# A change to a kernel

A Trainium2 kernel in raw Bass. Each change is traced through the code before it is run; then its result is given, and at the end why.

## The inputs

From the reference program:

~~~python
kernel_name = 'mk_xattn_seq_d1_seqx_r4_9a088f'
~~~

The reference program's inputs, by name, type and shape:

~~~text
x: float32 [2, 1024, 256]
ctx_768: float32 [2, 64, 192]
L0_xattn_ln1_g: float32 [256]
L0_xattn_ln1_b: float32 [256]
L0_xattn_ln2_g: float32 [256]
L0_xattn_ln2_b: float32 [256]
L0_xattn_ln3_g: float32 [256]
L0_xattn_ln3_b: float32 [256]
L0_xattn_sa_wq: float32 [256, 1024]
L0_xattn_sa_wk: float32 [256, 1024]
L0_xattn_sa_wv: float32 [256, 1024]
L0_xattn_sa_wo: float32 [1024, 256]
L0_xattn_sa_bo: float32 [256]
L0_xattn_ca_wq: float32 [256, 1024]
L0_xattn_ca_wk: float32 [192, 1024]
L0_xattn_ca_wv: float32 [192, 1024]
L0_xattn_ca_wo: float32 [1024, 256]
L0_xattn_ca_bo: float32 [256]
L0_xattn_ff_w1: float32 [256, 2048]
L0_xattn_ff_b1: float32 [2048]
L0_xattn_ff_w2: float32 [1024, 256]
L0_xattn_ff_b2: float32 [256]
~~~

## The kernel

This version passes the check below. Parts that the changes do not touch are left out, as marked.

~~~python
from contextlib import ExitStack
import concourse.bass as bass
from concourse import mybir
F32 = mybir.dt.float32
F32R = mybir.dt.float32r
ALU = mybir.AluOpType
ACT = mybir.ActivationFunctionType
AX = mybir.AxisListType.X
ds = bass.ds
P = 128
BANK = 512
EPS = 1e-5
def build_block(nc, x, cond, ln1_g, ln1_b, ln2_g, ln2_b, ln3_g, ln3_b, sa_wq, sa_wk, sa_wv, sa_wo, sa_bo,
                ca_wq, ca_wk, ca_wv, ca_wo, ca_bo, ff_w1, ff_b1, ff_w2, ff_b2, out):
    B, S, D = x.shape
# ... lines 16 to 20 left out
    NP = NH // 2
    NT = S // P
    KD = D // P
    NF = FF // P
    UP = 4
    NU = NP * UP
    UT = 4
# ... lines 28 to 30 left out
    with ExitStack() as ctx:
        def sb(name, shape, dt=F32):
            return ctx.enter_context(nc.sbuf_tensor(name, shape, dt))
        def sem(name):
            return ctx.enter_context(nc.semaphore(name))
        X = sb("X", [P, NT, D])
        hT = [sb("hT_hi", [P, KD, S], F32R), sb("hT_lo", [P, KD, S], F32R)]
        PR = sb("PR", [P, 2, UT, S])
# ... lines 39 to 51 left out
        ident = sb("ident", [P, P])
        bias_row = sb("bias_row", [P, 3, D])
        gb = sb("gb", [P, 3, 2, KD])
# ... lines 55 to 58 left out
        st = sb("st", [P, NT, 6])
        mv = sb("mv", [P, NT, 2])
        sd = sb("sd", [P, NT])
        rs = sb("rs", [P, NT])
# ... lines 63 to 69 left out
        VW_d = nc.dram_tensor("scratch_vw", [2, B, P, NP, D], F32, kind="Internal").ap()
        V_d = nc.dram_tensor("scratch_v", [NH, P, NT, P], F32, kind="Internal").ap()
        SC = [ctx.enter_context(nc.psum_tensor(f"SC{i}", [P, 2 * BANK], F32)) for i in range(2)]
        TP = [ctx.enter_context(nc.psum_tensor(f"TP{i}", [P, BANK], F32)) for i in range(2)]
        PV = ctx.enter_context(nc.psum_tensor("PV", [P, BANK], F32))
        MISC = ctx.enter_context(nc.psum_tensor("MISC", [P, BANK], F32))
        prf = PR[:, :, :, :].rearrange("p a b n -> p (a b) n")
        z = PR[:, 0, 0:2, :].rearrange("p a n -> p (a n)").rearrange("p (t d) -> p t d", d=D)
        h32 = PR[:, 0, 2:4, :]
        wk_a, wk_b, wv_a, wv_b = prf[:, 0, :], prf[0:DC - P, 1, :], prf[:, 2, :], prf[0:DC - P, 3, :]
        kblk = prf[:, 4:6, :].rearrange("p a n -> p (a n)").rearrange("p (n b c) -> p n b c", n=NP, b=B)
        vblk = prf[:, 6:8, :].rearrange("p a n -> p (a n)").rearrange("p (n b c) -> p n b c", n=NP, b=B)
# ... lines 82 to 96 stand in the diff
        m_m = sem("m_m"); m_vw = sem("m_vw")
        waited = sem("waited")
        p_id = sem("p_id"); p_blk = sem("p_blk")
        p_w = sem("p_w"); p_wo = [sem("p_wo0"), sem("p_wo1")]; p_f = sem("p_f"); p_wh = sem("p_wh")
        p_xb = sem("p_xb"); p_cn = sem("p_cn")
        s_pre = sem("s_pre"); d_pre = sem("d_pre"); a_pre = sem("a_pre")
        d_st = sem("d_st"); d_mv = sem("d_mv"); a_sd = sem("a_sd"); d_rs = sem("d_rs"); d_z = sem("d_z")
        s_tr = sem("s_tr"); d_h = sem("d_h"); a_hh = sem("a_hh"); d_hl = sem("d_hl")
        s_sc = sem("s_sc"); d_max = sem("d_max"); a_exp = sem("a_exp"); d_rd = sem("d_rd")
        s_pt = sem("s_pt"); a_ph = sem("a_ph"); d_pl = sem("d_pl"); s_pv = sem("s_pv")
        a_oh = sem("a_oh"); d_ol = sem("d_ol"); s_op = sem("s_op"); d_x = sem("d_x")
        s_qkv = sem("s_qkv"); a_qkv = sem("a_qkv"); d_qkv = sem("d_qkv")
        p_wv = sem("p_wv"); s_v = sem("s_v"); a_v = sem("a_v"); d_v = sem("d_v"); m_vst = [sem(f"m_vst{i}") for i in range(4)]
        s_cs = sem("s_cs"); d_cm = sem("d_cm"); d_cs = sem("d_cs"); a_ce = sem("a_ce")
        d_csum = sem("d_csum"); d_cr = sem("d_cr"); s_ct = sem("s_ct"); a_ch = sem("a_ch"); d_cl = sem("d_cl")
        s_co = sem("s_co"); d_cx = sem("d_cx")
        s_ff = sem("s_ff"); a_g = sem("a_g"); d_u = sem("d_u"); a_uh = sem("a_uh"); d_ul = sem("d_ul")
        s_w2 = sem("s_w2"); d_fx = sem("d_fx")
# ... lines 115 to 118 left out
        def wait_apart(eng, signal, value):
            eng.wait_ge(signal, value)
            eng.sem_inc(waited, 1)
        block = ctx.enter_context(nc.Block())
        @block.sync
        def _(sp):
            def move(to, of, signal):
                sp.dma_start(to.bitcast(F32), of.bitcast(F32)).then_inc(signal, 16)
            def load_w(p):
                for m, w in enumerate((sa_wq, sa_wk)):
                    sp.dma_start(w_raw[:, m, :, :], w.rearrange("(k p) n -> p k n", p=P)[:, :, ds(p * P, P)])\
                      .then_inc(m_w, 16)
            def load_wo(h, p):
                for half in range(2):
                    sp.dma_start(wo_raw[h][64 * half:64 * half + 64, :], sa_wo[ds(p * P + 64 * h, 64), :])\
                      .then_inc(m_wo[h], 16)
            def place_q(h, half, signal):
                r, cols = slice(64 * h, 64 * h + 64), slice(half * BANK, (half + 1) * BANK)
                move(QKS[0:64, 3 * h, cols], QKT[r, 0, cols], signal)
                move(QKS[64:128, 3 * h, cols], QKT[r, 1, cols], signal)
            def place_k(h):
                r = slice(64 * h, 64 * h + 64)
                move(QKS[0:64, 3 * h + 1:3 * h + 3, :], QKT[r, 2:4, :], m_qk[h])
                move(QKS[64:128, 3 * h + 1:3 * h + 3, :], QKT[r, 2:4, :], m_qk[h])
# ... lines 143 to 148 stand in the diff
            sp.dma_start(X[:, :, :], ca_wo.rearrange("(n p) d -> p n d", p=P)).then_inc(m_cao, 16)
            for i, v in enumerate((sa_bo, ca_bo, ff_b2)):
                sp.dma_start(bias_row[:, i, :], v.rearrange("(a n) -> a n", a=1).broadcast_to([P, D])).then_inc(m_cst, 16)
            with nc.allow_non_contiguous_dma(reason="small vectors by feature"):
                for i, (g_, b_) in enumerate(((ln1_g, ln1_b), (ln2_g, ln2_b), (ln3_g, ln3_b))):
                    sp.dma_start(gb[:, i, 0, :], g_.rearrange("(k p) -> p k", p=P)).then_inc(m_cst, 16)
                    sp.dma_start(gb[:, i, 1, :], b_.rearrange("(k p) -> p k", p=P)).then_inc(m_cst, 16)
                sp.dma_start(b1[:, :], ff_b1.rearrange("(k p) -> p k", p=P)).then_inc(m_cst, 16)
            sp.wait_ge(s_pre, 3)
            sp.dma_start(caq, ca_wq.rearrange("(k p) n -> p k n", p=P)).then_inc(m_caq, 16)
            load_w(0)
            load_wo(0, 0)
# ... lines 161 to 166 stand in the diff
                        for bb in range(B):
                            move(M_d[l, bb, :, i // 4, 256 * (i % 4):256 * (i % 4) + 256]
                                 .rearrange("p (n c) -> p n c", n=2), src[:, bb], m_scr[i % NPT])
# ... lines 170 to 178 stand in the diff
                        wait_apart(sp, p_w, g + 2)
                        load_w_next(p)
                    if not first:
                        wait_apart(sp, s_pv, NT * U0)
                        load_v(1, p)
                    wait_apart(sp, p_wo[1], g + 1)
                    load_wo_next(1, p)
                    wait_apart(sp, p_wo[0], g + 1)
# ... lines 187 to 189 left out
                    wait_apart(sp, d_qkv, NQ * (g + 1) + 3)
                    wait_apart(sp, s_sc, UT * (U0 + 2))
                    place_k(0)
                    place_q(0, 0, m_qk[0])
                    wait_apart(sp, d_qkv, NQ * (g + 1) + 4)
                    place_q(0, 1, m_q1[0])
                    wait_apart(sp, s_sc, UT * (U0 + 4))
# ... lines 197 to 199 left out
                    wait_apart(sp, s_pv, NT * (U0 + 2))
# ... lines 201 to 207 left out
                wait_apart(sp, d_qkv, NQ * (b * NP) + NQ)
# ... lines 209 to 211 left out
                for i in range(NV):
                    wait_apart(sp, d_v, b * NV + i + 1)
                    move(V_d[8 * (i % 2):8 * (i % 2) + 8, :, i // 2, :].rearrange("h p c -> p h c"), vstage[i % 4], m_vst[i % 4])
                for i in range(4):
                    wait_apart(sp, m_vst[i], 16 * (NV // 4) * (b + 1))
# ... lines 217 to 221 left out
                wait_apart(sp, p_w, b * NP + 1)
                load_w(1)
                moves(0, True, False)
                with sp.Fori(1, NP - 2) as p:
# ... lines 226 to 228 left out
                for i in range(NPT):
                    sp.wait_ge(m_scr[i], 64 * (16 // NPT))
                for h in range(2):
                    wait_apart(sp, m_qk[h], 64 * (b + 1) * NP)
                    wait_apart(sp, m_q1[h], 32 * (b + 1) * NP)
                for l in range(2):
                    move(Mx[l], M_d[l, ds(b, 1)].rearrange("a p k n -> p (a k) n"), m_m)
# ... lines 236 to 246 stand in the diff
                nc.gpsimd.tensor_copy(hi, raw).then_inc(p_wh, 1)
                pool.wait_ge(p_wh, count)
                return nc.gpsimd.tensor_tensor(lo, raw, hi.bitcast(F32), ALU.subtract)
            nc.gpsimd.memset(ident[:, :], 0.0).then_inc(p_id, 1)
            pool.wait_ge(p_id, 1)
            nc.gpsimd.affine_select(out=ident[:, :], in_=ident[:, :], compare_op=ALU.not_equal, fill=1.0,
# ... lines 253 to 257 left out
            def load_chunk(c):
                stage = f_raw[:, c % 2, :]
                if c < 4:
                    dma = pool.dma_start(stage, sa_wv[P * (c // 2):P * (c // 2 + 1), BANK * (c % 2):BANK * (c % 2 + 1)])
                elif c < 12:
                    k, n = (c - 4) // 4, (c - 4) % 4
                    dma = pool.dma_start(stage, ff_w1[P * k:P * (k + 1), BANK * n:BANK * (n + 1)])
                else:
                    dma = pool.dma_start(stage.rearrange("p (f d) -> p f d", d=D),
                                         ff_w2[2 * P * (c - 12):2 * P * (c - 11), :].rearrange("(f p) d -> p f d", p=P))
                dma.then_inc(m_f[c % 2], 16)
            def chunk(l, c):
                if c < 4:
                    return WV[l][:, c // 2, BANK * (c % 2):BANK * (c % 2 + 1)]
                if c < 12:
                    return W1[l][:, (c - 4) // 4, BANK * ((c - 4) % 4):BANK * ((c - 4) % 4 + 1)]
                return W2[l][:, 2 * (c - 12):2 * (c - 11), :].rearrange("p f d -> p (f d)")
            load_chunk(0)
            for c in range(CHUNKS):
# ... lines 277 to 280 left out
                pool.wait_ge(m_f[c % 2], 16 * (c // 2 + 1))
                done = split(f_raw[:, c % 2, :], chunk(0, c), chunk(1, c), 2 + c)
# ... lines 283 to 294 stand in the diff
                    if not (isinstance(p, int) and p == 0):
                        wait_apart(pool, s_op, 2 * UP * g - 4 * (1 - h))
                    else:
                        wait_apart(pool, d_z, NT * (3 * b + 1))
                    split(wo_raw[h][:, :], wo_s[h][0][:, :], wo_s[h][1][:, :], count).then_inc(p_wo[h], 1)
                def split_w(p, count):
                    g = b * NP + p
                    pool.wait_ge(m_w, 32 * (g + 1))
                    wait_apart(pool, s_qkv, NQ * g)
# ... lines 304 to 310 stand in the diff
                with pool.Fori(1, NP - 1) as p:
                    split_wo(0, p, base + 3 * p + 1)
                    split_w(p + 1, base + 3 * p + 2)
                    split_wo(1, p, base + 3 * p + 3)
                split_wo(0, NP - 1, base + 3 * (NP - 1) + 1)
                split_wo(1, NP - 1, base + 3 * (NP - 1) + 2)
# ... lines 317 to 330 stand in the diff
                        .then_inc(m_f[c % 2], 16)
                    wait_apart(pool, m_f[c % 2], 16 * (CHUNKS // 2 + 2 * b + c // 2 + 1))
                    split(f_raw[:, c % 2, :], chunk(0, c), chunk(1, c), base + 3 * NP + 1 + c).then_inc(p_f, 1)
        @block.tensor
        def _(pe):
            mm = nc.tensor.matmul
            pe.wait_ge(p_id, 2)
            pe.wait_ge(m_cnd, 16)
            nc.tensor.transpose(MISC[:, 0:P], cnd[:, 0:P], ident[:, :])
            nc.tensor.transpose(MISC[0:DC - P, P:2 * P], cnd[:, P:DC], ident[:, :]).then_inc(s_pre, 1)
            pe.wait_ge(d_pre, 1)
            pe.wait_ge(m_kv, 64)
            for m, (wa, wb) in enumerate(((wk_a, wk_b), (wv_a, wv_b))):
                for q in range(2):
                    for n in range(4 * q, 4 * q + 4):
                        o = SC[m][:, n * P:(n + 1) * P]
                        mm(o, wa[:, n * P:(n + 1) * P], cndT[:, 0, :], start=True, stop=False)
                        last = mm(o, wb[:, n * P:(n + 1) * P], cndT[0:DC - P, 1, :], start=False, stop=True)
                    last.then_inc(s_pre, 1)
            pe.wait_ge(m_caq, 16)
            for i in range(4):
                bank = (TP[0], TP[1], PV, MISC)[i]
                for n in (2 * i, 2 * i + 1):
                    for k in range(KD):
                        c = (n % 2) * D + k * P
                        last = nc.tensor.transpose(bank[:, c:c + P], caq[:, k, n * P:(n + 1) * P], ident[:, :])
                last.then_inc(s_pre, 1)
            pe.wait_ge(d_pre, 9)
            for i in range(16):
                bank = SC[i // 2 % 2][:, BANK * (i % 2):BANK * (i % 2 + 1)]
# ... lines 361 to 364 left out
                for a in range(2):
                    o = bank[:, 256 * a:256 * a + 256]
                    if i < 8:
                        k, n = i // 4, 2 * (i % 4) + a
                        last = mm(o, wqT[:, n, k * P:(k + 1) * P], kblk[:, n, :, :], start=True, stop=True)
# ... lines 370 to 382 stand in the diff
                    kind, half = PROJ[n]
                    m = "qk".index(kind)
                    for c, (l, r) in enumerate(TERMS):
                        for k in range(KD):
                            last = mm(bank[:, :], w_s[l][:, m, k, :], hT[r][:, k, half * BANK:(half + 1) * BANK],
                                      start=(c == 0 and k == 0), stop=(c == 2 and k == KD - 1))
                    last.then_inc(s_qkv, 1)
                def scores(tau):
                    h, qt = tau // 8 % 2, tau % 8
                    for half in range(2):
                        for l in range(2):
                            last = mm(SC[tau % 2][:, half * BANK:(half + 1) * BANK], QKS[:, 3 * h, qt * P:(qt + 1) * P],
                                      QKS[:, 3 * h + 1 + l, half * BANK:(half + 1) * BANK], start=(l == 0), stop=(l == 1))
                    last.then_inc(s_sc, 1)
                def attend(U, s, j):
                    h = s // 2
                    pe.wait_ge(d_pl, NT * U + j + 1)
                    for l in range(2):
                        last = mm(PV[:, :], VS[h][:, j, :], PT[l][:, j % NPT, :], start=(j == 0 and l == 0),
                                  stop=(j == NT - 1 and l == 1))
                    last.then_inc(s_pv, 1)
                def project_out(U, h, k):
                    for i in (2 * k, 2 * k + 1):
                        for c, (l, r) in enumerate(TERMS):
# ... lines 407 to 413 stand in the diff
                    project(n, (MISC, PV, TP[0], TP[1])[n])
                pe.wait_ge(p_f, 4 + b * CHUNKS)
                for i in range(NV):
                    bank = (SC[0][:, 0:BANK], SC[0][:, BANK:2 * BANK], SC[1][:, 0:BANK], SC[1][:, BANK:2 * BANK])[i % 4]
                    if i >= 4:
                        pe.wait_ge(d_v, b * NV + i - 3)
                    for c, (l, r) in enumerate(TERMS):
                        for k in range(KD):
                            last = mm(bank, hT[l][:, k, i // 2 * P:(i // 2 + 1) * P], WV[r][:, k, i % 2 * BANK:(i % 2 + 1) * BANK],
# ... lines 423 to 426 left out
                for tau in range(6):
                    if tau == 4:
                        pe.wait_ge(m_q1[0], 32 * (b * NP + 1))
                    if tau >= 2:
                        pe.wait_ge(a_exp, UT * NU * b + tau - 1)
                    scores(tau)
                def pair(p, first, last):
                    g, U0 = b * NP + p, b * NU + p * UP
                    for s in range(UP):
                        U = U0 + s
                        for jj in range(NT // 2):
                            if jj == 0:
                                pe.wait_ge(a_exp, UT * U + UT)
                            for j in (2 * jj, 2 * jj + 1):
                                if not (first and s == 0 and j < 2):
                                    pe.wait_ge(d_pl, NT * U + j - 1)
# ... lines 443 to 449 left out
                            if jj == 1:
                                if s % 2 == 0:
                                    pe.wait_ge(m_v[s // 2], 16 * (g + 1))
                                if not (first and s == 0):
                                    pe.wait_ge(d_ol, U)
# ... lines 455 to 465 left out
                            if jj in (0, 3) and s < 2 and not last:
# ... lines 467 to 469 left out
                                if n in (0, 1, 3) and not (first and s == 0):
                                    pe.wait_ge(d_x, 2 * U - 2 * (n == 0))
                                elif n > 0:
                                    pe.wait_ge(d_qkv, NQ * (g + 1) + n)
                                project(n, MISC)
                            if jj in (1, 2) and not (first and s == 0):
                                if jj == 1:
# ... lines 477 to 480 left out
                                    else:
                                        pe.wait_ge(d_x, 2 * U - 2)
                                else:
                                    pe.wait_ge(d_x, 2 * U - 1)
                                project_out(U - 1, (s - 1) % UP // 2, jj - 1)
                pair(0, True, False)
                with pe.Fori(1, NP - 1) as p:
                    pair(p, False, False)
                pair(NP - 1, False, True)
# ... lines 490 to 504 stand in the diff
                        for half in range(2):
                            for c, (l, r) in enumerate(TERMS):
                                for k in range(KD):
                                    last = mm(SC[t % 2][:, half * BANK:(half + 1) * BANK], hT[l][:, k, t * P:(t + 1) * P],
                                              Mx[r][:, k, half * BANK:(half + 1) * BANK],
                                              start=(c == 0 and k == 0), stop=(c == 2 and k == KD - 1))
                        last.then_inc(s_cs, 1)
                    if 2 <= t < NT + 2:
                        pe.wait_ge(p_cn, C - 1)
                        for k in range(2):
                            if t > 2:
                                pe.wait_ge(d_cl, 2 * (C - 2) + k - 1)
                            for i in range(4):
                                last = nc.tensor.transpose(TP[k][:, i * P:(i + 1) * P],
                                                           E[(t - 2) % 4][:, (4 * k + i) * P:(4 * k + i + 1) * P], ident[:, :])
                            last.then_inc(s_ct, 1)
                    if t >= 3:
                        if t == 3:
                            pe.wait_ge(m_vw, 32 * (b + 1))
                        if t >= 5:
                            pe.wait_ge(d_cx, C - 4)
                        pe.wait_ge(d_cl, 2 * (C - 3) + 2)
                        for n in range(NP):
                            for c, (l, r) in enumerate(TERMS):
                                last = mm((PV, MISC)[(t - 3) % 2][:, 0:D],
# ... lines 530 to 537 stand in the diff
                    for i in range(4):
                        bank = ((TP[0], TP[1]), (PV, MISC))[r][i // 2]
                        for c, (l, m) in enumerate(TERMS):
                            last = mm(bank[:, D * (i % 2):D * (i % 2) + D], PT[l][:, f % NPT, i * P:(i + 1) * P],
                                      W2[m][:, f, :], start=(f == 0 and c == 0 and i % 2 == 0),
# ... lines 543 to 550 stand in the diff
                            for part, col in enumerate((FF + f * P, f * P)):
                                for c, (l, m) in enumerate(TERMS):
                                    for k in range(KD):
                                        last = mm(SC[f % 2][:, part * BANK:(part + 1) * BANK], W1[l][:, k, col:col + P],
                                                  hT[m][:, k, r * BANK:(r + 1) * BANK],
# ... lines 556 to 560 left out
        def _(act):
            for i in range(16):
                bank = SC[i // 2 % 2][:, BANK * (i % 2):BANK * (i % 2 + 1)]
                act.wait_ge(s_pre, 10 + i)
                if i >= NPT:
                    act.wait_ge(m_scr[i % NPT], 64 * (i // NPT))
                nc.scalar.copy(PT[0][:, i % NPT, :], bank).then_inc(a_pre, 1)
# ... lines 568 to 579 stand in the diff
                    act.wait_ge(s_qkv, NQ * g + n + 1)
                    nc.scalar.mul(QKT[:, 2 * "qk".index(kind), half * BANK:(half + 1) * BANK], bank[:, :],
                                  SCALE if kind == "q" else 1.0).then_inc(a_qkv, 1)
                def exp(U0, tau):
                    u = tau // UT
                    act.wait_ge(d_max, UT * U0 + tau + 1)
                    nc.scalar.activation(PR[:, u % 2, tau % UT, :], SC[tau % 2][:, :], ACT.Exp,
                                         bias=nmax[:, tau % 4:tau % 4 + 1],
                                         accum_out=den[:, u % 2, tau % UT:tau % UT + 1]).then_inc(a_exp, 1)
                def split_out(U, first):
                    act.wait_ge(s_pv, NT * U + NT)
# ... lines 591 to 597 stand in the diff
                    act.wait_ge(s_v, b * NV + i + 1)
                    if i >= 4:
                        act.wait_ge(m_vst[i % 4], 16 * (b * (NV // 4) + i // 4))
# ... lines 601 to 606 stand in the diff
                    g, U0 = b * NP + p, b * NU + p * UP
                    for s in range(UP):
                        U = U0 + s
                        for jj in range(NT // 2):
                            if not last and ((s < 2 and jj == 1) or (1 <= s < 3 and jj == 0)):
                                n = 2 * s - 1 + jj
# ... lines 613 to 616 left out
                                split_qkv(g + 1, n, MISC)
                            for j in (2 * jj, 2 * jj + 1):
                                act.wait_ge(s_pt, NT * U + j + 1)
                                if not (first and s == 0 and j < NPT):
                                    act.wait_ge(s_pv, NT * U + j - NPT + 1)
                                nc.scalar.copy(PT[0][:, j % NPT, :], TP[j % 2][:, :]).then_inc(a_ph, 1)
                            if jj == 0 and not (first and s == 0):
                                split_out(U - 1, first and s == 1)
                            tau = UT * s + 5 + jj
                            if not (last and tau >= 16):
                                if jj == 3:
                                    act.wait_ge(d_rd, U + 1)
                                exp(U0, tau)
                pair(0, True, False)
# ... lines 631 to 650 stand in the diff
                        if f < NF:
                            act.wait_ge(s_ff, F + 1)
                            if r or f >= 2:
                                act.wait_ge(d_u, F - 1)
                            nc.scalar.activation(G[f % 2], SC[f % 2][:, 0:BANK], ACT.Gelu,
                                                 bias=b1[:, NF + f:NF + f + 1]).then_inc(a_g, 1)
                        if f >= 1:
                            act.wait_ge(d_u, F)
# ... lines 659 to 664 stand in the diff
            sub = ALU.subtract
            dve.wait_ge(s_pre, 1)
            V.tensor_copy(cndT[:, 0, :], MISC[:, 0:P])
            V.tensor_copy(cndT[0:DC - P, 1, :], MISC[0:DC - P, P:2 * P]).then_inc(d_pre, 1)
            dve.wait_ge(p_blk, 2)
            for m, blk in enumerate((kblk, vblk)):
                for q in range(2):
                    dve.wait_ge(s_pre, 2 + 2 * m + q)
                    for h in range(2):
                        rows = slice(64 * h, 64 * h + 64)
                        src = SC[m][rows, q * BANK:(q + 1) * BANK].rearrange("p (n b c) -> p n b c", n=4, b=B)
                        last = V.tensor_scalar(blk[rows, 4 * q:4 * q + 4, :, 64 * h:64 * h + 64], src,
                                               (SCALE, 1.0)[m], None, ALU.mult)
                    last.then_inc(d_pre, 1)
            for i in range(4):
                dve.wait_ge(s_pre, 6 + i)
                V.tensor_copy(wqT[:, 2 * i:2 * i + 2, :].rearrange("p n c -> p (n c)"),
                              (TP[0], TP[1], PV, MISC)[i][:, :]).then_inc(d_pre, 1)
            for i in range(16):
                bank = SC[i // 2 % 2][:, BANK * (i % 2):BANK * (i % 2 + 1)]
# ... lines 685 to 712 stand in the diff
                    m, cols = 2 * "qk".index(kind), slice(half * BANK, (half + 1) * BANK)
                    V.scalar_tensor_tensor(QKT[:, m + 1, cols], bank[:, :], SCALE if kind == "q" else 1.0,
                                           QKT[:, m, cols].bitcast(F32), ALU.mult, sub).then_inc(d_qkv, 1)
                def rowmax(U0, tau, fresh):
# ... lines 717 to 719 left out
                    V.tensor_reduce(nmax[:, tau % 4:tau % 4 + 1], SC[tau % 2][:, :], AX, ALU.max, negate=True).then_inc(d_max, 1)
                def split_out(U):
                    dve.wait_ge(a_oh, U + 1)
                    V.tensor_tensor(OT[1][:, :], PV[:, :], OT[0][:, :].bitcast(F32), sub).then_inc(d_ol, 1)
                def add_out(U, s, k):
                    dve.wait_ge(s_op, 2 * U + k + 1)
                    for i in (2 * k, 2 * k + 1):
                        t = UT * (s % 2) + i
                        last = V.scalar_tensor_tensor(X[:, t, :], MISC[:, D * (i % 2):D * (i % 2) + D],
                                                      rden[:, s % 2, i:i + 1], X[:, t, :], ALU.mult, ALU.add)
# ... lines 730 to 736 stand in the diff
                    dve.wait_ge(a_v, b * NV + i + 1)
                    V.tensor_tensor(vstage[i % 4][:, :, DH:P],
                                    SC[i % 4 // 2][:, BANK * (i % 2):BANK * (i % 2 + 1)].rearrange("p (h d) -> p h d", d=DH),
# ... lines 740 to 746 stand in the diff
                        U = U0 + s
                        for jj in range(NT // 2):
                            if not last and ((s < 2 and jj == 1) or (1 <= s < 3 and jj == 0)):
                                split_qkv(g + 1, 2 * s - 1 + jj, MISC)
                            if jj >= 2 and not (first and s == 0):
                                add_out(U - 1, (s - 1) % UP, jj - 2)
                            for j in (2 * jj, 2 * jj + 1):
                                dve.wait_ge(a_ph, NT * U + j + 1)
                                V.tensor_tensor(PT[1][:, j % NPT, :], TP[j % 2][:, :], PT[0][:, j % NPT, :].bitcast(F32),
                                                sub).then_inc(d_pl, 1)
                            if jj == 0:
                                if not (first and s == 0):
                                    split_out(U - 1)
                                dve.wait_ge(a_exp, UT * U + UT)
                                if not (first and s < 2):
                                    dve.wait_ge(d_x, 2 * U - 2)
                                V.reciprocal(rden[:, s % 2, :], den[:, s % 2, :]).then_inc(d_rd, 1)
# ... lines 764 to 779 stand in the diff
                        ps3 = SC[t % 2][:, :].rearrange("p (h k) -> p h k", k=T)
                        bc = lambda v: v[:, t % 2, :].rearrange("p (h a) -> p h a", a=1).to_broadcast([P, NH, T])
                        dve.wait_ge(s_cs, C + 1)
                        V.tensor_reduce(cmax[:, t % 2, :], ps3, AX, ALU.max).then_inc(d_cm, 1)
                        dve.wait_ge(d_cm, C + 1)
# ... lines 785 to 790 stand in the diff
                                        AX, ALU.add).then_inc(d_csum, 1)
                        dve.wait_ge(d_csum, C)
                        if t >= 3:
                            dve.wait_ge(p_cn, C - 2)
                        V.reciprocal(crec[:, (t - 1) % 2, :], csum[:, (t - 1) % 2, :]).then_inc(d_cr, 1)
                    if 2 <= t < NT + 2:
                        for k in range(2):
# ... lines 798 to 809 stand in the diff
                        if f < NF:
                            dve.wait_ge(a_g, F + 1)
                            if r or f >= 2:
                                dve.wait_ge(d_ul, F - 1)
                            V.scalar_tensor_tensor(U32[f % 2], SC[f % 2][:, BANK:2 * BANK], b1[:, f:f + 1], G[f % 2],
                                                   ALU.add, ALU.mult).then_inc(d_u, 1)
                        if f >= 1:
# ... lines 817 to 822 stand in the diff
                        V.tensor_tensor(xs, ((TP[0], TP[1]), (PV, MISC))[r][i][:, :], xs, ALU.add).then_inc(d_fx, 1)
_INS = ['x', 'ctx_768'] + ['L0_xattn_' + n for n in (
# ... lines 825 to 845 left out
~~~

## The check

Each version is built for the chip and then run in the instruction-level simulator with its race detector on. The run must end, and the outputs must be finite and agree with the reference within bounds. A version can fail by a data race, a semaphore race, a deadlock, NaN or inf, wrong values, a read of memory that it has not written, or a refusal by the build. The simulator fills memory that was never written with NaN and refuses most reads of bytes that still belong to an earlier tile.

## Change 1, to the kernel above

~~~diff
--- before.py
+++ after.py
@@ -82,15 +82,17 @@
         caq = prf[:, 0:2, :]
         wqT = prf[:, 2:4, :].rearrange("p a n -> p (a n)").rearrange("p (n c) -> p n c", c=D)
         E = [PR[:, 1, i, :] for i in range(4)]
-        G = [PR[:, 0, i, 0:BANK] for i in range(2)]
-        U32 = [PR[:, 0, 2 + i, 0:BANK] for i in range(2)]
+        G = [PR[:, 1, 2, i * BANK:(i + 1) * BANK] for i in range(2)]
+        U32 = [PR[:, 1, 3, i * BANK:(i + 1) * BANK] for i in range(2)]
+        XN = PR[:, 1, 0:2, :].rearrange("p a n -> p (a n)").rearrange("p (t d) -> p t d", d=D)
+        HB = [[SC[0][:, 0:BANK], SC[0][:, BANK:2 * BANK]], [PV[:, :], MISC[:, :]]]
         WV = [WV_hi, QKS[:, 4:6, :]]
         vstage = [VS[0][:, :, :], VS[1][:, :, :], VX[:, :, :], QKS[:, 3, :].rearrange("p (k c) -> p k c", c=P)]
         NV = 2 * NT
         Mx = [QKT[:, 0:2, :], QKT[:, 2:4, :]]
         vwf = QKS[:, 0:4, :].rearrange("p a n -> p (a n)").rearrange("p (l n d) -> p l n d", l=2, d=D)
         VWx = [vwf[:, 0], vwf[:, 1]]
-        m_x = sem("m_x"); m_out = sem("m_out"); m_cst = sem("m_cst"); m_cnd = sem("m_cnd")
+        m_x = sem("m_x"); x_free = sem("x_free"); m_out = sem("m_out"); m_cst = sem("m_cst"); m_cnd = sem("m_cnd")
         m_kv = sem("m_kv"); m_caq = sem("m_caq"); m_cao = sem("m_cao"); m_scr = [sem(f"m_scr{i}") for i in range(4)]
         m_w = sem("m_w"); m_wo = [sem("m_wo0"), sem("m_wo1")]; m_f = [sem("m_f0"), sem("m_f1")]
         m_qk = [sem("m_qk0"), sem("m_qk1")]; m_q1 = [sem("m_q10"), sem("m_q11")]; m_v = [sem("m_v0"), sem("m_v1")]
@@ -143,6 +145,8 @@
             def load_v(h, p):
                 move(VS[h][:, :, :], V_d[ds(2 * p + h, 1)].rearrange("a p k c -> p (a k) c"), m_v[h])
             cw = lambda w: (w[0:P, :], w[P:DC, :])
+            def load_x(b):
+                sp.dma_start(XN, x[ds(b, 1), :, :].rearrange("a (t p) d -> p (a t) d", p=P)).then_inc(m_x, 16)
             sp.dma_start(cnd[:, :], cond.rearrange("b t c -> (b t) c")).then_inc(m_cnd, 16)
             for dst, src in ((wk_a, cw(ca_wk)[0]), (wk_b, cw(ca_wk)[1]), (wv_a, cw(ca_wv)[0]), (wv_b, cw(ca_wv)[1])):
                 sp.dma_start(dst, src).then_inc(m_kv, 16)
@@ -161,6 +165,8 @@
             load_wo(1, 0)
             for i in range(16):
                 sp.wait_ge(d_pre, 10 + i)
+                if i == 7:
+                    load_x(0)
                 for l in range(2):
                     if i < 8:
                         src = PT[l][:, i % NPT, :].rearrange("p (n b c) -> p b n c", n=2, b=B)
@@ -170,9 +176,9 @@
                     else:
                         for bb in range(B):
                             move(VW_d[l, bb, :, i - 8, :], PT[l][:, i % NPT, 256 * bb:256 * bb + 256], m_scr[i % NPT])
+            sp.wait_ge(s_pre, 25)
+            sp.sem_inc(x_free, 1)
             with sp.Fori(0, B) as b:
-                sp.wait_ge(s_pre, 25)
-                sp.dma_start(X[:, :, :], x[ds(b, 1), :, :].rearrange("a (t p) d -> p (a t) d", p=P)).then_inc(m_x, 16)
                 def moves(p, first, last):
                     g, U0 = b * NP + p, b * NU + p * UP
                     if not last:
@@ -236,11 +242,15 @@
                 wait_apart(sp, s_sc, UT * NU * (b + 1))
                 for l in range(2):
                     move(VWx[l], VW_d[l, ds(b, 1)].rearrange("a p n d -> p (a n) d"), m_vw)
+                wait_apart(sp, s_ct, 2 * NT * (b + 1))
+                load_x(1 - b)
                 for r in range(2):
                     wait_apart(sp, d_fx, 2 * (2 * b + r + 1))
                     sp.dma_start(out[ds(b, 1), 512 * r:512 * r + 512, :].rearrange("a (t p) d -> p (a t) d", p=P),
                                  X[:, 4 * r:4 * r + 4, :]).then_inc(m_out, 16)
                 wait_apart(sp, m_out, 32 * (b + 1))
+                sp.sem_inc(x_free, 1)
+                wait_apart(sp, m_x, 16 * (b + 2))
         @block.gpsimd
         def _(pool):
             def split(raw, hi, lo, count):
@@ -283,12 +293,14 @@
                 done.then_inc(p_f, 1)
             NW0 = 1 + CHUNKS
             with pool.Fori(0, B) as b:
-                def add_bias(i):
-                    pool.wait_ge(d_z, NT * (3 * b + i + 1))
+                def add_bias(i, r):
+                    pool.wait_ge(d_z, NT * (3 * b + i) + 4 * r + 4)
                     if i == 0:
                         pool.wait_ge(m_cst, 16 * 10)
-                    nc.gpsimd.tensor_tensor(X[:, :, :], X[:, :, :],
-                                            bias_row[:, i:i + 1, :].to_broadcast([P, NT, D]), ALU.add).then_inc(p_xb, 1)
+                        pool.wait_ge(x_free, b + 1)
+                    rows = slice(4 * r, 4 * r + 4)
+                    nc.gpsimd.tensor_tensor(X[:, rows, :], (XN if i == 0 else X)[:, rows, :],
+                                            bias_row[:, i:i + 1, :].to_broadcast([P, 4, D]), ALU.add).then_inc(p_xb, 1)
                 def split_wo(h, p, count):
                     g = b * NP + p
                     pool.wait_ge(m_wo[h], 32 * (g + 1))
@@ -304,7 +316,8 @@
                     split(w_raw[:, :, :, :], w_s[0][:, :, :, :], w_s[1][:, :, :, :], count).then_inc(p_w, 1)
                 per_b = 3 * NP + 4
                 base = NW0 + b * per_b
-                add_bias(0)
+                add_bias(0, 0)
+                add_bias(0, 1)
                 split_wo(0, 0, base + 1)
                 split_w(1, base + 2)
                 split_wo(1, 0, base + 3)
@@ -317,14 +330,17 @@
                 pool.wait_ge(m_w, 32 * ((b + 1) * NP + 1))
                 wait_apart(pool, s_qkv, NQ * (b + 1) * NP)
                 split(w_raw[:, :, :, :], w_s[0][:, :, :, :], w_s[1][:, :, :, :], base + 3 * NP).then_inc(p_w, 1)
-                add_bias(1)
+                add_bias(1, 0)
                 for t in range(NT):
                     C = b * NT + t
                     pool.wait_ge(d_cr, C + 1)
                     e3 = E[t % 4].rearrange("p (h k) -> p h k", k=T)
                     nc.gpsimd.tensor_tensor(e3, e3, crec[:, t % 2, :].rearrange("p (h a) -> p h a", a=1)
                                             .to_broadcast([P, NH, T]), ALU.mult).then_inc(p_cn, 1)
-                add_bias(2)
+                    if t == 2:
+                        add_bias(1, 1)
+                add_bias(2, 0)
+                add_bias(2, 1)
                 wait_apart(pool, s_co, NT * (b + 1))
                 for c in range(4):
                     pool.dma_start(f_raw[:, c % 2, :], sa_wv[P * (c // 2):P * (c // 2 + 1), BANK * (c % 2):BANK * (c % 2 + 1)])\
@@ -370,13 +386,12 @@
                     else:
                         last = mm(o, vblk[:, i - 8, a, :], X[:, i - 8, :], start=True, stop=True)
                 last.then_inc(s_pre, 1)
-            def transpose_h(L):
-                for n in range(4):
-                    r, k = n // 2, n % 2
-                    pe.wait_ge(d_z, NT * L + 4 * r + 4)
+            def transpose_h(L, r):
+                pe.wait_ge(d_z, NT * L + 4 * r + 4)
+                for k in range(2):
                     for i in range(4):
-                        last = nc.tensor.transpose(SC[r][:, k * BANK + i * P:k * BANK + (i + 1) * P],
-                                                   z[:, 4 * r + i, k * P:(k + 1) * P], ident[:, :])
+                        last = nc.tensor.transpose(HB[r][k][:, i * P:(i + 1) * P], z[:, 4 * r + i, k * P:(k + 1) * P],
+                                                   ident[:, :])
                     last.then_inc(s_tr, 1)
             with pe.Fori(0, B) as b:
                 def project(n, bank):
@@ -407,7 +422,8 @@
                             last = mm(MISC[:, D * (i % 2):D * (i % 2) + D], OT[l][:, i * P:(i + 1) * P],
                                       wo_s[h][r][:, :], start=(c == 0), stop=(c == 2))
                     last.then_inc(s_op, 1)
-                transpose_h(3 * b)
+                for r in range(2):
+                    transpose_h(3 * b, r)
                 pe.wait_ge(d_hl, 4 * (3 * b) + 4)
                 pe.wait_ge(p_w, b * NP + 1)
                 for n in range(NQ):
@@ -490,15 +506,23 @@
                 UE = (b + 1) * NU
                 for j in (NT - 2, NT - 1):
                     attend(UE - 1, 3, j)
+                transpose_h(3 * b + 1, 0)
                 pe.wait_ge(d_ol, UE)
                 for k in range(2):
                     pe.wait_ge(d_x, 2 * UE - 2 + k)
                     project_out(UE - 1, 1, k)
-                transpose_h(3 * b + 1)
-                pe.wait_ge(d_hl, 4 * (3 * b + 1) + 4)
+                L2, L3 = 3 * b + 1, 3 * b + 2
                 pe.wait_ge(m_m, 32 * (b + 1))
                 for t in range(NT + 3):
                     C = b * NT + t
+                    if t == 2:
+                        transpose_h(L2, 1)
+                    if t == 3:
+                        pe.wait_ge(d_h, 4 * L2 + 4)
+                    if t in (0, NT // 2):
+                        pe.wait_ge(d_hl, 4 * L2 + (2 if t == 0 else 4))
+                    if t == NT + 2:
+                        transpose_h(L3, 0)
                     if t < NT:
                         if t >= 2:
                             pe.wait_ge(d_cs, C - 1)
@@ -530,8 +554,6 @@
                                           PT[l][:, (2 * (t - 3) + n // 4) % NPT, (n % 4) * P:(n % 4 + 1) * P], VWx[r][:, n, :],
                                           start=(n == 0 and c == 0), stop=(n == NP - 1 and c == 2))
                         last.then_inc(s_co, 1)
-                transpose_h(3 * b + 2)
-                pe.wait_ge(d_hl, 4 * (3 * b + 2) + 4)
                 pe.wait_ge(p_f, CHUNKS)
                 def ff_down(F, r, f):
                     pe.wait_ge(d_ul, F + 1)
@@ -543,8 +565,11 @@
                                       stop=(f == NF - 1 and c == 2), skip_group_check=True)
                     last.then_inc(s_w2, 1)
                 for r in range(2):
+                    pe.wait_ge(d_hl, 4 * L3 + 2 * r + 2)
                     for f in range(NF + 2):
                         F = b * 2 * NF + r * NF + f
+                        if r == 0 and f == 2:
+                            transpose_h(L3, 1)
                         if f < NF:
                             if r or f >= 2:
                                 pe.wait_ge(d_u, F - 1)
@@ -568,12 +593,13 @@
             for i in range(NPT):
                 act.wait_ge(m_scr[i], 64 * (16 // NPT))
             with act.Fori(0, B) as b:
-                def norm(L):
-                    act.wait_ge(d_mv, NT * (L + 1))
-                    nc.scalar.activation(sd[:, :], mv[:, :, 1], ACT.Sqrt, bias=EPS).then_inc(a_sd, 1)
-                    for n in range(4):
-                        r, k = n // 2, n % 2
-                        act.wait_ge(d_h, 4 * L + n + 1)
+                def root(L, r):
+                    act.wait_ge(d_mv, NT * L + 4 * r + 4)
+                    nc.scalar.activation(sd[:, 4 * r:4 * r + 4], mv[:, 4 * r:4 * r + 4, 1], ACT.Sqrt, bias=EPS)\
+                        .then_inc(a_sd, 1)
+                def split_h(L, r):
+                    for k in range(2):
+                        act.wait_ge(d_h, 4 * L + 2 * r + k + 1)
                         nc.scalar.copy(hT[0][:, k, r * BANK:(r + 1) * BANK], h32[:, k, r * BANK:(r + 1) * BANK]).then_inc(a_hh, 1)
                 def split_qkv(g, n, bank):
                     kind, half = PROJ[n]
@@ -591,7 +617,9 @@
                     if not first:
                         act.wait_ge(s_op, 2 * U)
                     nc.scalar.copy(OT[0][:, :], PV[:, :]).then_inc(a_oh, 1)
-                norm(3 * b)
+                for step in (root, split_h):
+                    for r in range(2):
+                        step(3 * b, r)
                 for n in range(NQ):
                     split_qkv(b * NP, n, (MISC, PV, TP[0], TP[1])[n])
                 for i in range(NV):
@@ -601,6 +629,7 @@
                     nc.scalar.copy(vstage[i % 4][:, :, 0:DH],
                                    SC[i % 4 // 2][:, BANK * (i % 2):BANK * (i % 2 + 1)].rearrange("p (h d) -> p h d", d=DH))\
                         .then_inc(a_v, 1)
+                act.wait_ge(p_xb, 6 * b + 2)
                 for tau in range(5):
                     exp(b * NU, tau)
                 def pair(p, first, last):
@@ -631,20 +660,29 @@
                 with act.Fori(1, NP - 1) as p:
                     pair(p, False, False)
                 pair(NP - 1, False, True)
+                L2, L3 = 3 * b + 1, 3 * b + 2
+                root(L2, 0)
                 split_out((b + 1) * NU - 1, False)
-                norm(3 * b + 1)
-                for t in range(NT + 2):
+                split_h(L2, 0)
+                root(L2, 1)
+                for t in range(NT + 3):
                     C = b * NT + t
                     if t < NT:
                         act.wait_ge(d_cs, C + 1)
                         nc.scalar.activation(E[t % 4], E[t % 4], ACT.Exp).then_inc(a_ce, 1)
-                    if t >= 2:
+                    if t == 1:
+                        split_h(L2, 1)
+                    if t == NT + 1:
+                        root(L3, 0)
+                    if t == NT + 2:
+                        split_h(L3, 0)
+                    if 2 <= t < NT + 2:
                         for k in range(2):
                             act.wait_ge(s_ct, 2 * (C - 2) + k + 1)
                             if t >= 4:
                                 act.wait_ge(s_co, C - 3)
                             nc.scalar.copy(PT[0][:, (2 * (t - 2) + k) % NPT, :], TP[k][:, :]).then_inc(a_ch, 1)
-                norm(3 * b + 2)
+                root(L3, 1)
                 for r in range(2):
                     for f in range(NF + 1):
                         F = b * 2 * NF + r * NF + f
@@ -659,6 +697,8 @@
                             if r or f - 1 >= NPT:
                                 act.wait_ge(s_w2, F - NPT)
                             nc.scalar.copy(PT[0][:, (f - 1) % NPT, :], U32[(f - 1) % 2]).then_inc(a_uh, 1)
+                        if r == 0 and f == 1:
+                            split_h(L3, 1)
         @block.vector
         def _(dve):
             V = nc.vector
@@ -685,28 +725,29 @@
                 dve.wait_ge(a_pre, i + 1)
                 V.tensor_tensor(PT[1][:, i % NPT, :], bank, PT[0][:, i % NPT, :].bitcast(F32), sub).then_inc(d_pre, 1)
             with dve.Fori(0, B) as b:
-                def norm(L, i):
-                    for t in range(NT):
-                        V.bn_stats(st[:, t, :], X[:, t, :]).then_inc(d_st, 1)
-                    wait_apart(dve, d_st, NT * (L + 1))
-                    for t in range(NT):
+                def stats(L, tiles, src):
+                    for t in tiles:
+                        V.bn_stats(st[:, t, :], src[:, t, :]).then_inc(d_st, 1)
+                    wait_apart(dve, d_st, NT * L + tiles[-1] + 1)
+                    for t in tiles:
                         V.bn_aggr(mv[:, t, :], st[:, t, :]).then_inc(d_mv, 1)
-                    dve.wait_ge(a_sd, L + 1)
-                    V.reciprocal(rs[:, :], sd[:, :]).then_inc(d_rs, 1)
-                    dve.wait_ge(d_rs, L + 1)
-                    for t in range(NT):
-                        V.tensor_scalar(z[:, t, :], X[:, t, :], mv[:, t, 0:1], rs[:, t:t + 1], sub, ALU.mult).then_inc(d_z, 1)
-                    for n in range(5):
-                        r, k = n // 2, n % 2
-                        if n < 4:
-                            dve.wait_ge(s_tr, 4 * L + n + 1)
-                            V.tensor_scalar(h32[:, k, r * BANK:(r + 1) * BANK], SC[r][:, k * BANK:(k + 1) * BANK],
-                                            gb[:, i, 0, k:k + 1], gb[:, i, 1, k:k + 1], ALU.mult, ALU.add).then_inc(d_h, 1)
-                        if n >= 1:
-                            r, k = (n - 1) // 2, (n - 1) % 2
-                            dve.wait_ge(a_hh, 4 * L + n)
-                            V.tensor_tensor(hT[1][:, k, r * BANK:(r + 1) * BANK], h32[:, k, r * BANK:(r + 1) * BANK],
-                                            hT[0][:, k, r * BANK:(r + 1) * BANK].bitcast(F32), sub).then_inc(d_hl, 1)
+                def scale(L, r, src):
+                    rows = slice(4 * r, 4 * r + 4)
+                    dve.wait_ge(a_sd, 2 * L + r + 1)
+                    V.reciprocal(rs[:, rows], sd[:, rows]).then_inc(d_rs, 1)
+                    dve.wait_ge(d_rs, 2 * L + r + 1)
+                    for t in range(4 * r, 4 * r + 4):
+                        V.tensor_scalar(z[:, t, :], src[:, t, :], mv[:, t, 0:1], rs[:, t:t + 1], sub, ALU.mult).then_inc(d_z, 1)
+                def gain(L, r, i):
+                    for k in range(2):
+                        dve.wait_ge(s_tr, 4 * L + 2 * r + k + 1)
+                        V.tensor_scalar(h32[:, k, r * BANK:(r + 1) * BANK], HB[r][k], gb[:, i, 0, k:k + 1],
+                                        gb[:, i, 1, k:k + 1], ALU.mult, ALU.add).then_inc(d_h, 1)
+                def split_h(L, r):
+                    for k in range(2):
+                        dve.wait_ge(a_hh, 4 * L + 2 * r + k + 1)
+                        V.tensor_tensor(hT[1][:, k, r * BANK:(r + 1) * BANK], h32[:, k, r * BANK:(r + 1) * BANK],
+                                        hT[0][:, k, r * BANK:(r + 1) * BANK].bitcast(F32), sub).then_inc(d_hl, 1)
                 def split_qkv(g, n, bank):
                     kind, half = PROJ[n]
                     dve.wait_ge(a_qkv, NQ * g + n + 1)
@@ -730,7 +771,13 @@
                     last.then_inc(d_x, 1)
                 dve.wait_ge(m_x, 16 * (b + 1))
                 dve.wait_ge(m_cst, 160)
-                norm(3 * b, 0)
+                stats(3 * b, range(NT), XN)
+                for r in range(2):
+                    scale(3 * b, r, XN)
+                for r in range(2):
+                    gain(3 * b, r, 0)
+                for r in range(2):
+                    split_h(3 * b, r)
                 for n in range(NQ):
                     split_qkv(b * NP, n, (MISC, PV, TP[0], TP[1])[n])
                 for i in range(NV):
@@ -740,7 +787,7 @@
                                     vstage[i % 4][:, :, 0:DH].bitcast(F32), sub).then_inc(d_v, 1)
                 for tau in range(6):
                     rowmax(b * NU, tau, tau < 4)
-                dve.wait_ge(p_xb, 3 * b + 1)
+                dve.wait_ge(p_xb, 6 * b + 2)
                 def pair(p, first, last):
                     g, U0 = b * NP + p, b * NU + p * UP
                     for s in range(UP):
@@ -764,16 +811,21 @@
                             tau = UT * s + 6 + jj
                             if not (last and tau >= 16):
                                 rowmax(U0, tau, False)
+                            if last and s == 3 and jj == 3:
+                                stats(3 * b + 1, range(NT // 2), X)
                 pair(0, True, False)
                 with dve.Fori(1, NP - 1) as p:
                     pair(p, False, False)
                 pair(NP - 1, False, True)
+                L2, L3 = 3 * b + 1, 3 * b + 2
+                scale(L2, 0, X)
                 split_out((b + 1) * NU - 1)
-                for k in range(2):
-                    add_out((b + 1) * NU - 1, 3, k)
+                gain(L2, 0, 1)
+                add_out((b + 1) * NU - 1, 3, 0)
+                split_h(L2, 0)
+                add_out((b + 1) * NU - 1, 3, 1)
                 dve.wait_ge(d_x, 2 * NU * (b + 1))
-                norm(3 * b + 1, 1)
-                dve.wait_ge(p_xb, 3 * b + 2)
+                stats(L2, range(NT // 2, NT), X)
                 for t in range(NT + 3):
                     C = b * NT + t
                     if t < NT:
@@ -785,6 +837,8 @@
                         if t >= 4:
                             dve.wait_ge(s_ct, 2 * (C - 3))
                         V.tensor_tensor(E[t % 4].rearrange("p (h k) -> p h k", k=T), ps3, bc(cmax), sub).then_inc(d_cs, 1)
+                    if t == 0:
+                        scale(L2, 1, X)
                     if 1 <= t < NT + 1:
                         dve.wait_ge(a_ce, C)
                         V.tensor_reduce(csum[:, (t - 1) % 2, :], E[(t - 1) % 4].rearrange("p (h k) -> p h k", k=T),
@@ -798,12 +852,25 @@
                             dve.wait_ge(a_ch, 2 * (C - 2) + k + 1)
                             slot = (2 * (t - 2) + k) % NPT
                             V.tensor_tensor(PT[1][:, slot, :], TP[k][:, :], PT[0][:, slot, :].bitcast(F32), sub).then_inc(d_cl, 1)
+                    if t == 1:
+                        gain(L2, 1, 1)
+                        split_h(L2, 1)
+                    if t == NT:
+                        dve.wait_ge(d_cx, b * NT + NT // 2)
+                        stats(L3, range(NT // 2), X)
+                    if t == NT + 1:
+                        scale(L3, 0, X)
+                    if t == NT + 2:
+                        gain(L3, 0, 2)
+                        split_h(L3, 0)
                     if t >= 3:
+                        if t in (3, 3 + NT // 2):
+                            dve.wait_ge(p_xb, 6 * b + 3 + t // 5)
                         dve.wait_ge(s_co, C - 2)
                         V.tensor_tensor(X[:, t - 3, :], (PV, MISC)[(t - 3) % 2][:, 0:D], X[:, t - 3, :], ALU.add).then_inc(d_cx, 1)
                 dve.wait_ge(d_cx, NT * (b + 1))
-                norm(3 * b + 2, 2)
-                dve.wait_ge(p_xb, 3 * b + 3)
+                stats(L3, range(NT // 2, NT), X)
+                scale(L3, 1, X)
                 for r in range(2):
                     for f in range(NF + 1):
                         F = b * 2 * NF + r * NF + f
@@ -817,6 +884,10 @@
                             dve.wait_ge(a_uh, F)
                             V.tensor_tensor(PT[1][:, (f - 1) % NPT, :], U32[(f - 1) % 2],
                                             PT[0][:, (f - 1) % NPT, :].bitcast(F32), sub).then_inc(d_ul, 1)
+                        if r == 0 and f == 1:
+                            gain(L3, 1, 2)
+                            split_h(L3, 1)
+                    dve.wait_ge(p_xb, 6 * b + 5 + r)
                     dve.wait_ge(s_w2, NF * (2 * b + r + 1))
                     for i in range(2):
                         xs = X[:, 4 * r + 2 * i:4 * r + 2 * i + 2, :].rearrange("p t d -> p (t d)")
~~~

### Trace

1. The diff, hunk by hunk:
   - Views: G and U32 move to PR[:,1,2] and PR[:,1,3]. New XN is PR[:,1,0:2]. New HB banks are SC[0] halves, PV and MISC. New semaphore x_free.
   - SP: load_x(0) at i=7, x_free after s_pre 25, load_x(1-b) after s_ct, x_free after m_out, m_x wait.
   - Pool: add_bias is split in halves, six p_xb per batch.
   - PE: transpose_h takes a half and is interleaved with cross attention and the FFN.
   - ACT: norm becomes root and split_h, with a p_xb wait before exp.
   - DVE: norm becomes stats, scale, gain and split_h. stats of layer 2 tiles 0-3 moves inside the last pair at s=3, jj=3. p_xb waits are renumbered.

2. First load. XN overlays kblk (prf rows 4 and 5). Does a kblk reader remain at i=7? `sp.wait_ge(d_pre, 17)` has 9 + 8 increments, so DVE has consumed the banks of i=0..7, the only matmuls that read kblk. Closed. X still holds ca_wo until s_pre = 1+4+4+16 = 25. x_free rises after that, and Pool waits `x_free, b + 1` before its first write to X. Batch 1 needs x_free 2, which follows m_out 32.

3. Second load. `s_ct, 2 * NT * (b + 1)` is 16 in batch 0: all transposes of E are complete, so E[0] and E[1] are free. G and U32 use rows 2 and 3 and do not touch XN. m_x reaches 32 and DVE of b=1 waits 32. Batch 1 reloads x[0] harmlessly, and SP waits 48.

4. XN readers against exp. tau=4 is u=1 and writes PR[:,1,0]. ACT waits `p_xb, 6 * b + 2` first. Both Pool reads are then complete, and the second came after d_z 8, hence after DVE's scale. Closed by that line.

5. Layer 1 counts: root r=0,1 gives a_sd 1,2. scale waits 2L+r+1 = 1,2. d_rs is the same, and d_z is 4 then 8. Transposes give s_tr 1..4, gain d_h 1..4, split a_hh and d_hl 1..4. All match. Projection writes MISC and PV only after d_hl 4.

6. Layer 2, first half. z tiles 0-3 are PR[:,0,0], and the last unit (s=3) uses PR[:,1], so scale does not meet its transposes. transpose_h(L2,0) fills SC[0]. Cross scores at t=0 reuse SC[0] only after d_hl 4*L2+2. Closed.

7. Layer 2, second half. transpose_h(L2,1) at t=2 writes PV and MISC. It waits d_z for tiles 4-7, which follows DVE's `d_x, 2 * NU * (b + 1)`, so the last add_out has read MISC. PE waits d_h 4*L2+4 at t=3 before s_co output, and d_hl 4*L2+4 at t=4 before reading tile 4 of hT. Matches.

8. Layer 3 order. DVE at t=8 waits d_cx b*8+4, with tiles 0..4 issued by t=7; root at ACT t=9, scale at DVE t=9, transposes at PE t=10, gain and split at t=10. No cycle. In the FFN, transpose_h(L3,1) at f=2 precedes PE's d_u wait, so DVE's gain at f=1 is served. r=1 writes PV and MISC after d_hl 4*L3+4.

9. p_xb in DVE: t=3 asks 6b+3+0, t=7 asks 6b+3+1, and the FFN halves ask 6b+5 and 6b+6. Pool supplies 3, 4, 5, 6 in that order. add_bias(1,1) after its t=2 needs d_z from DVE t=0. Closed.

10. The moved stats. At last, s=3, jj=3 the DVE stream is:
    - `add_out(U - 1, (s - 1) % UP, jj - 2)` = add_out(U-1, 2, 1), which writes X tiles UT*0+2 and 3, with d_x incremented on the last only.
    - waits on a_ph NT*U+7 and NT*U+8, each with a tensor_tensor into PT[1].
    - rowmax is skipped, since tau = 12+6+3 = 21.
    - `stats(3 * b + 1, range(NT // 2), X)`: bn_stats reads X tiles 0..3.

    Is the write of tiles 2 and 3 complete for that read? Its d_x value is 2(U-1)+2 = 2U. The last d_x wait on DVE is `2 * U - 2` at jj=0. The old norm had `dve.wait_ge(d_x, 2 * NU * (b + 1))` ahead of all its bn_stats. Now that wait stands after the new stats and covers only tiles 4-7.

11. Could another engine carry the order? a_ph NT*U+8 comes from ACT after s_pt NT*U+8, and PE's transpose of j=7 waits `d_pl, NT * U + 6`, the increment of j=5, issued by DVE at jj=2, before this add_out. PE's own d_x waits in the unit are at most 2U-1. d_x 2U is awaited by PE only after the pair, in `d_x, 2 * UE - 2 + k` with k=0. Tiles 0 and 1 are covered: add_out k=1 waits s_op 2U, issued after PE saw d_x 2U-1. Tiles 2 and 3 are not covered by any printed line. Lines 443 to 449 of PE are left out, and no printed line suggests an order there.

12. Does DVE program order suffice? The Trainium skill's VectorE page states that the DRAIN does not make a same-engine read-after-write safe and that a semaphore is one remedy. It also says one intervening DVE op removed the stale read when measured, so silicon might return right values. The race detector judges ordering rather than timing, however. The kernel waits on its own engine for such pairs: d_st before bn_aggr, d_rs before z, d_cm before the subtraction, d_csum before reciprocal, d_cx before stats of L3. The pair in step 10 lacks one.

13. Weighing. Counts, banks and progress all close. The remaining fault is the unordered write and read of X tiles 2 and 3 on VectorE, present in every batch on every schedule. Values would probably be right, so the forecast is a report by the race detector, a data race on X. The doubt left is whether the detector accepts the intervening operations as order.

Verdict before the run: it fails with a data race (chance of passing: 22 in 100).

### Result

The version failed with a data race.

~~~text
RaceCondition: Single-core race (core 0)
READ(X) without proper synchronization with prior op WRITE(X) which is DVE instruction #680, but this READ is only synchronized with DVE instructions through #679.
Prior Instruction I-6746 : DVE TensorScalarPtr wait:S[s_op]>=R[DVE_tmp_6743] out=[dt.float32@X_set+512:[[2048, 128], [1, 256]]] in=[dt.float32@MISC_set:[[512, 128], [1, 256]], dt.float32@rden_set+2:[[8, 128], [1, 1]], dt.float32@X_set+512:[[2048, 128], [1, 256]]] op0=AluOpType.mult reverse0=False op1=AluOpType.add reverse1=False apply_transpose=False is_tensor_scalar_addr=False is_scalar_tensor_tensor=True is_tensor_tensor_scan=False negate_second_output=False 
Current Instruction I-6758 : DVE BNStats out=[dt.float32@st_set+12:[[48, 128], [1, 6]]] in=[dt.float32@X_set+512:[[2048, 128], [1, 256]]]  update:S[d_st]++1
~~~

## Trying a fix

Step 10 found this fault. DVE instruction #680 (I-6746) is the `add_out` write at X+512, tile 2. BNStats I-6758 reads that tile into st+12, synchronized only through #679. A repair needs `d_x` at 2U before the moved `stats`; waiting there covers tiles 2 and 3.

~~~diff
--- before.py
+++ after.py
@@ -813,4 +813,5 @@
                                 rowmax(U0, tau, False)
                             if last and s == 3 and jj == 3:
+                                dve.wait_ge(d_x, 2 * U)
                                 stats(3 * b + 1, range(NT // 2), X)
                 pair(0, True, False)
~~~

`add_out(U - 1, 2, 1)` raises `d_x` to 2(U-1)+2 = 2U, so the new wait covers every earlier write of tiles 0 to 3. Both increments are already issued in DVE order and their `s_op` waits are passed, so no cycle arises. Later increments follow the wait on DVE. The second-half stats, the layer 3 stats and the bias halves have their own waits. The remaining doubt is a later fault that this early stop hid. Chance of passing: 80 in 100.

The patched version passed the check.

The run confirms that the wait for `d_x` at 2U orders the moved reads, and that no further fault stops the check; the patched version was not run on a chip. It cures the fault with a real completion wait and keeps the whole change. A wait just before tile 2's `bn_stats` would serve too.

## Why change 1 failed

The deciding rule is the race detector's, seen in its message: a read must be synchronized with the prior write, even when one engine issues both. Before the change, the old norm stood after `dve.wait_ge(d_x, 2 * NU * (b + 1))`, which covered all eight tiles of X.

On a chip (not run), the VectorE page says a back-to-back dependent read can be stale, while one intervening DVE op removed that. Here five DVE ops lie between each write and its read, so likely only the checker objects; that is a measurement, not a guarantee.

The trace in hindsight. The forecast was right, and by the real cause. Step 10 decided it, and step 11 set the boundary between the covered tiles 0 and 1 and the uncovered tiles 2 and 3.

Step 11 left PE's omitted lines open; the result settles that they supply no order. Step 13's doubt whether the detector accepts intervening operations as order is settled: it does not. The pass of the patched version bears out step 13's view that this was the remaining fault under the check. Its "Values would probably be right" remains a guess, not run.

To carry over. When a read is moved earlier on the same engine, ahead of the semaphore wait that guarded it, recount which of that engine's own writes the remaining waits cover, directly or through another engine, tile by tile. Intervening VectorE ops do not count as order for the race detector.
